# Moving the x1 spill from the Pool queue to the SP queue in two-tile pieces, with per-tile waits before the residual overwrites its source

A Trainium2 kernel in raw Bass, reviewed for correctness before it was run.

## The reference

~~~python
import numpy as np
import jax
import jax.numpy as jnp
def _softmax(x, axis=-1):
    return jax.nn.softmax(x, axis=axis)
def _gelu(x):
    return jax.nn.gelu(x, approximate=True)
def _silu(x):
    return jax.nn.silu(x)
def _sigmoid(x):
    return jax.nn.sigmoid(x)
def _layernorm(x, axis=-1, eps=1e-05):
    m = jnp.mean(x, axis=axis, keepdims=True)
    v = jnp.var(x, axis=axis, keepdims=True)
    return (x - m) / jnp.sqrt(v + eps)
def _scatter_add(tgt, idx, src, axis=0):
    return tgt.at[idx].add(src)
def _segment_sum(src, seg, n):
    return jax.ops.segment_sum(src, seg, n)
kernel_name = 'mk_adaln_d1_jaxref_r4_f242aa'
def setup_inputs(seed: int=0):
    np.random.seed(seed)
    _w = jnp.asarray
    def _L0_attn_setup():
        import jax, jax.numpy as jnp
        import numpy as np
        B, T, C, H = (4, 512, 256, 8)
        D = C // H
        def _rope_tables(t, d, base=10000.0):
            inv = 1.0 / base ** (jnp.arange(0, d, 2, dtype=jnp.float32) / d)
            freqs = jnp.outer(jnp.arange(t, dtype=jnp.float32), inv)
            cos = jnp.concatenate([jnp.cos(freqs)] * 2, axis=-1)
            sin = jnp.concatenate([jnp.sin(freqs)] * 2, axis=-1)
            return (cos, sin)
        def _apply_rope(x, cos, sin):
            d2 = x.shape[-1] // 2
            x1, x2 = (x[..., :d2], x[..., d2:])
            rot = jnp.concatenate([-x2, x1], axis=-1)
            return x * cos + rot * sin
        key = jax.random.key(seed)
        ks = jax.random.split(key, 8)
        x = jax.random.normal(ks[0], (B, T, C), jnp.float32)
        w = lambda k: jax.random.normal(k, (C, C), jnp.float32) * 0.02
        signs = np.array([[1 if i >> b & 1 else -1 for b in range(3)] for i in range(8)], np.float32)
        head_dirs = jnp.asarray(signs / np.sqrt(3.0))
        return {'x': x, 'Wq': w(ks[1]), 'Wk': w(ks[2]), 'Wv': w(ks[3]), 'Wo': w(ks[4]), 'ln_g': jnp.ones((C,), jnp.float32), 'ln_b': jnp.zeros((C,), jnp.float32), 'head_scales': jax.random.normal(ks[5], (H,), jnp.float32) * 0.1, 'head_dirs': head_dirs}
    _L0_attn_in = _L0_attn_setup()
    def _L0_ffn_setup():
        import jax, jax.numpy as jnp
        import numpy as np
        DIM = 256
        DEPTH = 2
        HEADS = 8
        DIM_HEAD = 64
        WINDOW = 128
        INNER = HEADS * DIM_HEAD
        HID = int(DIM * 4 * 2 / 3)
        B, N = (2, 2048)
        QK_SCALE = 8.0
        def shift_token(t):
            t1, t2 = jnp.split(t, 2, axis=-1)
            t2 = jnp.pad(t2, ((0, 0), (1, 0), (0, 0)))[:, :-1]
            return jnp.concatenate([t1, t2], axis=-1)
        def l2norm(t):
            return t / jnp.clip(jnp.linalg.norm(t, axis=-1, keepdims=True), 1e-12)
        def rotate_half(x):
            x1, x2 = jnp.split(x, 2, axis=-1)
            return jnp.concatenate([-x2, x1], axis=-1)
        def rotary_xpos(q, k):
            n = q.shape[-2]
            half_idx = jnp.arange(0, DIM_HEAD, 2, dtype=jnp.float32)
            inv_freq = 1.0 / 10000.0 ** (half_idx / DIM_HEAD)
            t = jnp.arange(n, dtype=jnp.float32)
            freqs = t[:, None] * inv_freq[None, :]
            freqs = jnp.concatenate([freqs, freqs], axis=-1)
            base = (half_idx + 0.4 * DIM_HEAD) / (1.4 * DIM_HEAD)
            power = (t - n // 2) / float(WINDOW // 2)
            scale = base[None, :] ** power[:, None]
            scale = jnp.concatenate([scale, scale], axis=-1)
            cos, sin = (jnp.cos(freqs), jnp.sin(freqs))
            q = q * cos * scale + rotate_half(q) * sin * scale
            k = k * cos / scale + rotate_half(k) * sin / scale
            return (q, k)
        def local_attention(q, k, v):
            b, h, n, d = q.shape
            w = n // WINDOW
            bq = q.reshape(b, h, w, WINDOW, d) * QK_SCALE
            bk = k.reshape(b, h, w, WINDOW, d)
            bv = v.reshape(b, h, w, WINDOW, d)
            def look_around(t):
                p = jnp.pad(t, ((0, 0), (0, 0), (1, 0), (0, 0), (0, 0)))
                return jnp.concatenate([p[:, :, :w], p[:, :, 1:]], axis=3)
            bk, bv = (look_around(bk), look_around(bv))
            bt = jnp.arange(n).reshape(w, WINDOW)
            btp = jnp.pad(bt, ((1, 0), (0, 0)), constant_values=-1)
            btk = jnp.concatenate([btp[:w], btp[1:]], axis=1)
            sim = jnp.einsum('bhwid,bhwjd->bhwij', bq, bk)
            i = bt[:, :, None]
            j = btk[:, None, :]
            mask = (i < j) | (i > j + WINDOW) | (j == -1)
            sim = jnp.where(mask, -jnp.finfo(sim.dtype).max, sim)
            attn = jax.nn.softmax(sim, axis=-1)
            out = jnp.einsum('bhwij,bhwjd->bhwid', attn, bv)
            return out.reshape(b, h, n, d)
        def _layer(x, wqkv, qs, ksc, wo, lg, lb, w1, b1, w2, b2):
            b, n, _ = x.shape
            h = shift_token(x)
            qkv = h @ wqkv
            q, k, v = jnp.split(qkv, 3, axis=-1)
            to_heads = lambda t: t.reshape(b, n, HEADS, DIM_HEAD).transpose(0, 2, 1, 3)
            q, k, v = (to_heads(q), to_heads(k), to_heads(v))
            q = l2norm(q) * qs
            k = l2norm(k) * ksc
            q, k = rotary_xpos(q, k)
            o = local_attention(q, k, v)
            o = o.transpose(0, 2, 1, 3).reshape(b, n, INNER)
            x = x + o @ wo
            h = shift_token(x)
            mu = h.mean(-1, keepdims=True)
            var = h.var(-1, keepdims=True)
            h = (h - mu) / jnp.sqrt(var + 1e-05) * lg + lb
            h = h @ w1 + b1
            a, g = jnp.split(h, 2, axis=-1)
            h = a * jax.nn.gelu(g, approximate=False)
            x = x + h @ w2 + b2
            return x
        key = jax.random.key(seed)
        ks = jax.random.split(key, 6)
        return {'x': jax.random.normal(ks[0], (B, N, DIM), jnp.float32), 'wqkv': jax.random.normal(ks[1], (DEPTH, DIM, 3 * INNER), jnp.float32) * 0.02, 'q_scale': jnp.ones((DEPTH, DIM_HEAD), jnp.float32), 'k_scale': jnp.ones((DEPTH, DIM_HEAD), jnp.float32), 'wo': jax.random.normal(ks[2], (DEPTH, INNER, DIM), jnp.float32) * 0.02, 'ln_g': jnp.ones((DEPTH, DIM), jnp.float32), 'ln_b': jnp.zeros((DEPTH, DIM), jnp.float32), 'w1': jax.random.normal(ks[3], (DEPTH, DIM, 2 * HID), jnp.float32) * 0.02, 'b1': jnp.zeros((DEPTH, 2 * HID), jnp.float32), 'w2': jax.random.normal(ks[4], (DEPTH, HID, DIM), jnp.float32) * 0.02, 'b2': jnp.zeros((DEPTH, DIM), jnp.float32)}
    _L0_ffn_in = _L0_ffn_setup()
    _L0_c = _w((lambda *s: np.random.randn(*s).astype(np.float32) * 0.05)(2, 256))
    _L0_wmod = _w((lambda *s: np.random.randn(*s).astype(np.float32) * 0.05)(256, 6 * 256) * 256 ** (-0.5))
    _d = {'L0_attn_x': _L0_attn_in['x'], 'L0_attn_Wq': _L0_attn_in['Wq'], 'L0_attn_Wk': _L0_attn_in['Wk'], 'L0_attn_Wv': _L0_attn_in['Wv'], 'L0_attn_Wo': _L0_attn_in['Wo'], 'L0_attn_ln_g': _L0_attn_in['ln_g'], 'L0_attn_ln_b': _L0_attn_in['ln_b'], 'L0_attn_head_scales': _L0_attn_in['head_scales'], 'L0_attn_head_dirs': _L0_attn_in['head_dirs'], 'L0_ffn_wqkv': _L0_ffn_in['wqkv'], 'L0_ffn_q_scale': _L0_ffn_in['q_scale'], 'L0_ffn_k_scale': _L0_ffn_in['k_scale'], 'L0_ffn_wo': _L0_ffn_in['wo'], 'L0_ffn_ln_g': _L0_ffn_in['ln_g'], 'L0_ffn_ln_b': _L0_ffn_in['ln_b'], 'L0_ffn_w1': _L0_ffn_in['w1'], 'L0_ffn_b1': _L0_ffn_in['b1'], 'L0_ffn_w2': _L0_ffn_in['w2'], 'L0_ffn_b2': _L0_ffn_in['b2'], 'L0_c': _L0_c, 'L0_wmod': _L0_wmod}
    _x0 = _d['L0_attn_x']
    _d['L0_attn_x'] = jax.random.normal(jax.random.fold_in(jax.random.key(seed), 1), (2, 2048, 256), dtype=_x0.dtype)
    del _x0
    return _d
def reference(L0_attn_x, L0_attn_Wq, L0_attn_Wk, L0_attn_Wv, L0_attn_Wo, L0_attn_ln_g, L0_attn_ln_b, L0_attn_head_scales, L0_attn_head_dirs, L0_ffn_wqkv, L0_ffn_q_scale, L0_ffn_k_scale, L0_ffn_wo, L0_ffn_ln_g, L0_ffn_ln_b, L0_ffn_w1, L0_ffn_b1, L0_ffn_w2, L0_ffn_b2, L0_c, L0_wmod):
    def _L0_attn_ref(x, Wq, Wk, Wv, Wo, ln_g, ln_b, head_scales, head_dirs):
        import jax, jax.numpy as jnp
        import numpy as np
        B, T, C, H = (4, 512, 256, 8)
        D = C // H
        def _rope_tables(t, d, base=10000.0):
            inv = 1.0 / base ** (jnp.arange(0, d, 2, dtype=jnp.float32) / d)
            freqs = jnp.outer(jnp.arange(t, dtype=jnp.float32), inv)
            cos = jnp.concatenate([jnp.cos(freqs)] * 2, axis=-1)
            sin = jnp.concatenate([jnp.sin(freqs)] * 2, axis=-1)
            return (cos, sin)
        def _apply_rope(x, cos, sin):
            d2 = x.shape[-1] // 2
            x1, x2 = (x[..., :d2], x[..., d2:])
            rot = jnp.concatenate([-x2, x1], axis=-1)
            return x * cos + rot * sin
        b, t, c = x.shape
        h = head_dirs.shape[0]
        d = c // h
        scale = 1.0 / jnp.sqrt(jnp.asarray(d, x.dtype))
        mu = jnp.mean(x, axis=-1, keepdims=True)
        var = jnp.mean((x - mu) ** 2, axis=-1, keepdims=True)
        xn = (x - mu) * jax.lax.rsqrt(var + 1e-05) * ln_g + ln_b
        q = (xn @ Wq.T).reshape(b, t, h, d).transpose(0, 2, 1, 3)
        k = (xn @ Wk.T).reshape(b, t, h, d).transpose(0, 2, 1, 3)
        v = (xn @ Wv.T).reshape(b, t, h, d).transpose(0, 2, 1, 3)
        cos, sin = _rope_tables(t, d)
        q = _apply_rope(q, cos, sin)
        k = _apply_rope(k, cos, sin)
        causal = jnp.tril(jnp.ones((t, t), bool))
        scores = jnp.einsum('bhqd,bhkd->bhqk', q, k) * scale
        scores = jnp.where(causal, scores, -jnp.inf)
        attn = jax.nn.softmax(scores, axis=-1)
        out = jnp.einsum('bhqk,bhkd->bhqd', attn, v)
        qp = jnp.einsum('bhtd,hd->bht', q[..., :3], head_dirs)
        kp = jnp.einsum('bhtd,hd->bht', k[..., :3], head_dirs)
        geo = qp[..., :, None] * kp[..., None, :]
        geo = jnp.where(causal, geo, -jnp.inf)
        geo_attn = jax.nn.softmax(geo, axis=-1)
        geo_out = jnp.einsum('bhqk,bhkd->bhqd', geo_attn, v)
        out = out + head_scales[None, :, None, None] * jax.lax.stop_gradient(geo_out - out)
        out = out.transpose(0, 2, 1, 3).reshape(b, t, c) @ Wo.T
        return x + out
    def _L0_ffn_ref(x, wqkv, q_scale, k_scale, wo, ln_g, ln_b, w1, b1, w2, b2):
        import jax, jax.numpy as jnp
        import numpy as np
        DIM = 256
        DEPTH = 2
        HEADS = 8
        DIM_HEAD = 64
        WINDOW = 128
        INNER = HEADS * DIM_HEAD
        HID = int(DIM * 4 * 2 / 3)
        B, N = (2, 2048)
        QK_SCALE = 8.0
        def shift_token(t):
            t1, t2 = jnp.split(t, 2, axis=-1)
            t2 = jnp.pad(t2, ((0, 0), (1, 0), (0, 0)))[:, :-1]
            return jnp.concatenate([t1, t2], axis=-1)
        def l2norm(t):
            return t / jnp.clip(jnp.linalg.norm(t, axis=-1, keepdims=True), 1e-12)
        def rotate_half(x):
            x1, x2 = jnp.split(x, 2, axis=-1)
            return jnp.concatenate([-x2, x1], axis=-1)
        def rotary_xpos(q, k):
            n = q.shape[-2]
            half_idx = jnp.arange(0, DIM_HEAD, 2, dtype=jnp.float32)
            inv_freq = 1.0 / 10000.0 ** (half_idx / DIM_HEAD)
            t = jnp.arange(n, dtype=jnp.float32)
            freqs = t[:, None] * inv_freq[None, :]
            freqs = jnp.concatenate([freqs, freqs], axis=-1)
            base = (half_idx + 0.4 * DIM_HEAD) / (1.4 * DIM_HEAD)
            power = (t - n // 2) / float(WINDOW // 2)
            scale = base[None, :] ** power[:, None]
            scale = jnp.concatenate([scale, scale], axis=-1)
            cos, sin = (jnp.cos(freqs), jnp.sin(freqs))
            q = q * cos * scale + rotate_half(q) * sin * scale
            k = k * cos / scale + rotate_half(k) * sin / scale
            return (q, k)
        def local_attention(q, k, v):
            b, h, n, d = q.shape
            w = n // WINDOW
            bq = q.reshape(b, h, w, WINDOW, d) * QK_SCALE
            bk = k.reshape(b, h, w, WINDOW, d)
            bv = v.reshape(b, h, w, WINDOW, d)
            def look_around(t):
                p = jnp.pad(t, ((0, 0), (0, 0), (1, 0), (0, 0), (0, 0)))
                return jnp.concatenate([p[:, :, :w], p[:, :, 1:]], axis=3)
            bk, bv = (look_around(bk), look_around(bv))
            bt = jnp.arange(n).reshape(w, WINDOW)
            btp = jnp.pad(bt, ((1, 0), (0, 0)), constant_values=-1)
            btk = jnp.concatenate([btp[:w], btp[1:]], axis=1)
            sim = jnp.einsum('bhwid,bhwjd->bhwij', bq, bk)
            i = bt[:, :, None]
            j = btk[:, None, :]
            mask = (i < j) | (i > j + WINDOW) | (j == -1)
            sim = jnp.where(mask, -jnp.finfo(sim.dtype).max, sim)
            attn = jax.nn.softmax(sim, axis=-1)
            out = jnp.einsum('bhwij,bhwjd->bhwid', attn, bv)
            return out.reshape(b, h, n, d)
        def _layer(x, wqkv, qs, ksc, wo, lg, lb, w1, b1, w2, b2):
            b, n, _ = x.shape
            h = shift_token(x)
            qkv = h @ wqkv
            q, k, v = jnp.split(qkv, 3, axis=-1)
            to_heads = lambda t: t.reshape(b, n, HEADS, DIM_HEAD).transpose(0, 2, 1, 3)
            q, k, v = (to_heads(q), to_heads(k), to_heads(v))
            q = l2norm(q) * qs
            k = l2norm(k) * ksc
            q, k = rotary_xpos(q, k)
            o = local_attention(q, k, v)
            o = o.transpose(0, 2, 1, 3).reshape(b, n, INNER)
            x = x + o @ wo
            h = shift_token(x)
            mu = h.mean(-1, keepdims=True)
            var = h.var(-1, keepdims=True)
            h = (h - mu) / jnp.sqrt(var + 1e-05) * lg + lb
            h = h @ w1 + b1
            a, g = jnp.split(h, 2, axis=-1)
            h = a * jax.nn.gelu(g, approximate=False)
            x = x + h @ w2 + b2
            return x
        for l in range(DEPTH):
            x = _layer(x, wqkv[l], q_scale[l], k_scale[l], wo[l], ln_g[l], ln_b[l], w1[l], b1[l], w2[l], b2[l])
        return x
    x = L0_attn_x
    mod = (_silu(L0_c) @ L0_wmod).reshape(L0_c.shape[0], 6, 1, -1)
    sa, ca, ga, sb, cb, gb = (mod[:, 0], mod[:, 1], mod[:, 2], mod[:, 3], mod[:, 4], mod[:, 5])
    ga = (2 * (ga >= 0) - 1) * jnp.maximum(jnp.abs(ga), 0.25)
    gb = (2 * (gb >= 0) - 1) * jnp.maximum(jnp.abs(gb), 0.25)
    h = _layernorm(x, axis=-1) * (1 + ca) + sa
    x = x + ga * _L0_attn_ref(h, L0_attn_Wq, L0_attn_Wk, L0_attn_Wv, L0_attn_Wo, L0_attn_ln_g, L0_attn_ln_b, L0_attn_head_scales, L0_attn_head_dirs)
    h = _layernorm(x, axis=-1) * (1 + cb) + sb
    x = x + gb * _L0_ffn_ref(h, L0_ffn_wqkv, L0_ffn_q_scale, L0_ffn_k_scale, L0_ffn_wo, L0_ffn_ln_g, L0_ffn_ln_b, L0_ffn_w1, L0_ffn_b1, L0_ffn_w2, L0_ffn_b2)
    return x
_drawn_inputs = setup_inputs
def setup_inputs(seed=0):
    import zlib
    import numpy as np
    out = dict(_drawn_inputs(seed))
    spreads = {'L0_attn_ln_g': (1.0, 0.6),
     'L0_attn_ln_b': (0.0, 0.8),
     'L0_ffn_q_scale': (1.0, 0.6),
     'L0_ffn_k_scale': (1.0, 0.6),
     'L0_ffn_ln_g': (1.0, 0.6),
     'L0_ffn_ln_b': (0.0, 0.8),
     'L0_ffn_b1': (0.0, 0.8),
     'L0_ffn_b2': (0.0, 0.8)}
    factors = {'L0_attn_Wq': 8.0,
     'L0_attn_Wk': 8.0,
     'L0_attn_Wv': 8.0,
     'L0_attn_Wo': 8.0,
     'L0_attn_head_scales': 8.0,
     'L0_attn_head_dirs': 8.0,
     'L0_ffn_wqkv': 7.671,
     'L0_ffn_wo': 7.507,
     'L0_ffn_w1': 4.941,
     'L0_ffn_w2': 4.928}
    for name, (base, spread) in spreads.items():
        noise = np.random.default_rng([zlib.crc32(name.encode()), seed]).standard_normal(out[name].shape)
        drawn = base * np.exp(spread * noise) if base else spread * noise
        out[name] = jnp.asarray(drawn.astype(out[name].dtype))
    for name, factor in factors.items():
        out[name] = (out[name] * factor).astype(out[name].dtype)
    return out
~~~

## The kernel before

This version passed the check below.

Parts that the change does not touch are left out, as marked.

~~~python
import math
from contextlib import ExitStack
import numpy as np
import concourse.bass as bass
from concourse import mybir
from concourse.bass import ds
F32 = mybir.dt.float32
F32R = mybir.dt.float32r
BF16 = mybir.dt.bfloat16
ALU = mybir.AluOpType
ACT = mybir.ActivationFunctionType
AX = mybir.AxisListType
P = 128
B, T, C = 2, 2048, 256
NT = T // P
TILES = B * NT
CC = C // P
GT = 4
GTOK = GT * P
GROUPS = TILES // GT
GPB = GROUPS // B
H, D = 8, 32
BH = B * H
EPS = 1e-5
NEG = -1e30
DEPTH, LD, HID = 2, 64, 682
INNER = H * LD
HC = (HID + P - 1) // P
HLAST = HID - (HC - 1) * P
HFULL, GATE_ROW = (HC - 1) * P, P // 2
UP = 2 * HFULL + GATE_ROW + HLAST
PIECE = 3 * INNER
W1_PIECE, W2_PIECE, PIECES = 0, CC, DEPTH * (2 * CC + 2)
PER_LAYER = 2 * CC + 2
WQKV_PIECE, WO_PIECE = CC + 1, 2 * CC + 1
START = 1
XS = NT + 1
# ... lines 38 to 46 left out
class Shared:
    def __init__(self, nc, ctx):
# ... lines 49 to 59 left out
        self.q_parts = nc.dram_tensor("q_parts", [2, BH, D, T], F32).ap()
        self.k_parts = nc.dram_tensor("k_parts", [2, BH, D, T], F32).ap()
        self.dots = nc.dram_tensor("dots", [2, BH, T], F32).ap()
        self.maxima = nc.dram_tensor("maxima", [BH, 2 * NT, P], F32).ap()
        self.geo = nc.dram_tensor("geo", [BH, 2, T], F32).ap()
        self.sums = nc.dram_tensor("sums", [BH, 2, T], F32).ap()
        self.shares = nc.dram_tensor("shares", [BH, 2, T], F32).ap()
        self.o_t = nc.dram_tensor("o_t", [B * GPB * H, D, GTOK], F32).ap()
        self.x1 = nc.dram_tensor("x1", [B * T, C], F32).ap()
        self.pieces = nc.dram_tensor("weight_parts", [2, BH - 1, P, PIECE], F32).ap()
def allocators(nc, ctx, sems, prefix=""):
    def sb(name, shape, dt=F32, side="left"):
        return ctx.enter_context(nc.sbuf_tensor(prefix + name, shape, dt, side=side))
    def ps(name, shape, dt=F32):
        return ctx.enter_context(nc.psum_tensor(prefix + name, shape, dt))
    def sem(name):
        return sems.enter_context(nc.semaphore(prefix + name))
    return sb, ps, sem
def prime(nc, sems, more=()):
    extra = dict(more)
    with nc.Block() as block:
        @block.sync
        def _(sp):
            for name, s in sems.items():
                sp.sem_inc(s, START + extra.get(name, 0))
def row_tiles(x):
    return x.rearrange("(t p) c -> p t c", p=P)
class FirstWeights:
# ... lines 88 to 95 left out
def setup_phase(nc, S, E, io):
    with ExitStack() as ctx:
# ... lines 98 to 109 left out
        EXP_DONE, WIDE_DONE, MOD_DONE = 1, 2, 3
# ... lines 111 to 177 left out
def qkv_phase(nc, S, E, io):
    with ExitStack() as ctx:
# ... lines 180 to 203 left out
        with nc.Block() as block:
# ... lines 205 to 220 left out
            def _(pool):
                with pool.Fori(0, GROUPS) as n:
                    pool.wait_ge(q["x_used"], n + START)
                    pool.dma_start(xin[:, :, :], row_tiles(io["x"])[:, ds(n * GT, GT), :]).then_inc(x_in, 16)
                    for k, (given, done) in enumerate((("var1", "rstd1"), ("var2", "rstd2"))):
                        pool.wait_ge(q[given], n + 1 + START)
                        pool.tensor_tensor(rstd[:, k, :], var[:, k, :], S.half[:, 0:GT], ALU.pow).then_inc(q[done], 1)
            @block.scalar
            def _(act):
                def inputs(n):
                    for k in range(CC):
                        act.wait_ge(q["xt_ready"], CC * n + k + 1 + START)
                        act.wait_ge(q["v_ready"], 2 * n + START)
                        act.activation(xnt[:, k, :], tp[:, k, :], ACT.Identity, bias=ln_b[:, k:k + 1],
                                       scale=ln_g[:, k:k + 1]).then_inc(q["xnt_ready"], 1)
                    act.activation(S.h1[:, ds(n * GT, GT), :], h_now[:, :, :], ACT.Copy).then_inc(q["h_kept"], 1)
                def group(n, more):
                    for u in range(4):
# ... lines 239 to 302 left out
            def _(dve):
                LINKS = 5
# ... lines 305 to 368 left out
PRIMES = (("l_p_done", P0), ("l_pv_done", P0), ("f_act_done", P0), ("f_act_lo", P0), ("p_x2_done", P0), ("p_x1_ready", P0), ("p_normed", P0))
class Projection:
    def __init__(self, nc, ctx, ahead, S, W, io):
# ... lines 372 to 382 left out
        self.q = {n: sem("p_" + n) for n in names}
    def x1(self, n):
        return self.S.h1[:, ds(n * GT, GT), :]
    def mod(self, n, s):
# ... lines 387 to 390 left out
    def fetch_x(self, sp, n, p):
        sp.dma_start(self.xin[p][:, :, :], row_tiles(self.io["x"])[:, ds(n * GT, GT), :]).then_inc(self.x_in[p], 16)
    def fetch_o(self, sp, n, p):
        for k in range(CC):
# ... lines 395 to 458 left out
    def gate(self, dve, first, end):
        q = self.q
        for n in range(first, end):
            dve.tensor_tensor(self.x1(n), self.x1(n), self.mod(n, 2), ALU.mult).then_inc(q["x_gated"], 1)
    def vector(self, dve):
        q = self.q
        def residual(n, p):
# ... lines 466 to 468 left out
            dve.wait_ge(q["x_gated"], GROUPS + START)
            dve.tensor_tensor(self.x1(n), self.x1(n), self.y_ps[:, p, :, :], ALU.add).then_inc(q["x1_ready"], 1)
            dve.wait_ge(q["x1_ready"], n + 1 + P0 + START)
            dve.memset(self.carrier[:, :], 0.0)
# ... lines 473 to 503 left out
def attention_phase(nc, S, io, ctx, values):
    NG = NT // GT
    A_TILES = [(it, c) for it in range(NT) for c in range(it // GT + 1)]
    NA = len(A_TILES)
    B_STEPS = [(g, j) for g in range(NG) for j in range(GT * g + GT)]
    NB = len(B_STEPS)
    BURSTS = NB // 2
    ROWS = 3 * D
    MAXROW, ALLROWS = ROWS, ROWS + 2
    PSLOTS, GSLOTS = 4, 4
    ABANKS, STBANKS = 3, 3
    HALF, VW = 2 * D, D + 1
    SETS = 2
    THIRDS = [slice(n * PIECE // 3, (n + 1) * PIECE // 3) for n in range(3)]
    HIGH_AFTER, LOW_AFTER = (28, 30, 32), BURSTS - 3
    PARTS = ((0, 2 * GT), (2 * GT, GT), (3 * GT, GT))
    ENDS = [max(x for x, (it, _) in enumerate(A_TILES) if it < first + n) for first, n in PARTS]
    OWN, OWN_FIRST = ENDS[1] + 1, NA - ENDS[1] - 1
# ... lines 522 to 525 left out
    FIRST_ITEMS = [(0, x) for x in range(ENDS[0] + 3)] + [(0, ("rows", 0))] + [(0, x) for x in range(ENDS[0] + 3, OWN)]
    ORDER = {item: n for n, item in enumerate(FIRST_ITEMS + [item for b in range(BH) for step in range(NB) for item in max_items(b, step)])}
# ... lines 528 to 559 left out
    SETUP, CHAIN = 2 * SETS + 1, 5
    LOAD, SENT, OUT = 16 * 6, 16 * 3, 16 * NG
    PROBS0, ST0, PV0, O0 = GSLOTS - 1, STBANKS - 1, PSLOTS - 1, 1
    values.close()
    W = later_buffers(nc, S, ctx)
# ... lines 565 to 570 left out
    with nc.Block() as block:
# ... lines 572 to 727 left out
        def _(pe):
            def maxima(a, x):
# ... lines 730 to 739 left out
                if x == 0:
                    pe.wait_ge(loads[s], a // SETS * LOAD + LOAD + START)
                width = min(GTOK, (it + 1) * P - c * GTOK)
                diag = c == it // GT
                ins = pe.matmul(slot[:, 0:width], q3[s][0:ROWS, it * P:(it + 1) * P], k3[s][0:ROWS, c * GTOK:c * GTOK + width], start=True, stop=not diag)
                if diag:
                    ins = pe.matmul(slot[:, width - P:width], S.ident_bf[:, :], mask_n[:, :], start=False, stop=True)
                ins.then_inc(q["a_ready"], 1)
            def scores(b, s, i):
                g, j = B_STEPS[i]
                off = max(0, j - GT * g) * P
                for part, (first, _) in enumerate(PARTS):
                    if j == 0 and g * GT == first:
                        pe.wait_ge(q["max_in"], 16 * (b * len(PARTS) + part + 1) + START)
                pe.wait_ge(q["st_used"], b * NB + i - STBANKS + 1 + ST0 + START)
                out = st_ps[:, (b * NB + i) % STBANKS, :]
                diag = j >= GT * g
                ins = pe.matmul(out[:, off:GTOK], k3[s][:, j * P:(j + 1) * P], q3[s][:, g * GTOK + off:(g + 1) * GTOK], start=True, stop=not diag)
                if diag:
                    ins = pe.matmul(out[:, off:off + P], S.ident_bf[:, :], mask_t[:, :], start=False, stop=True)
# ... lines 760 to 802 left out
        def _(act):
# ... lines 804 to 810 left out
            def turn(b, before, more):
                for s, (g, j) in enumerate(B_STEPS):
# ... lines 813 to 817 left out
                    act.activation(probs[:, s % PSLOTS, 1, off:GTOK], geo_x[:, s % GSLOTS, off:GTOK], ACT.Exp).then_inc(q["probs_ready"], 1)
                    if before and s == 2:
                        keep(b - 1, NG - 1)
                    for g0 in range(NG - 1):
                        if s == last_of_group[g0] + 3:
                            keep(b, g0)
                    if not more and s == 4:
                        act.wait_ge(q["values_in"], BH + START)
                        act.wait_ge(q["pv_done"], b * NB + PV0 + START)
                        W.load_local(act, S, io, 0)
                    if more and s in HIGH_AFTER:
                        piece_high(b, THIRDS[HIGH_AFTER.index(s)])
            act.wait_ge(q["kp_turned"], 1 + START)
# ... lines 831 to 837 left out
        def _(dve):
            def maxima(a, x):
                n = ORDER[a, x]
                dve.wait_ge(q["a_ready"], n + 1 + START)
                if isinstance(x, tuple):
                    part = x[1]
                    if a:
# ... lines 845 to 847 left out
                it, c = A_TILES[x]
                width = min(GTOK, (it + 1) * P - c * GTOK)
                dve.reduce_max(chunk_max[:, it, c:c + 1], a_ps[:, n % ABANKS, 0:width], AX.X).then_inc(q["a_used"], 1)
                if x in ENDS:
# ... lines 852 to 861 left out
            def exponents(b, i):
# ... lines 863 to 870 left out
                if j >= GT * g:
                    diagonals = b * NT + j + 1 + START
                    ins.then_inc(q["geo_link"], 1)
                    dve.wait_ge(q["geo_link"], diagonals)
                    ins = dve.tensor_tensor(out[:, off:off + P], out[:, off:off + P], later[:, :], ALU.min)
                ins.then_inc(q["geo_ready"], 1)
            def piece_low(k, n):
# ... lines 878 to 885 left out
            def turn(b, s, k, before, more):
                for p in range(BURSTS):
# ... lines 888 to 890 left out
                    for i in (2 * p + 2, 2 * p + 3):
                        if i < NB:
                            exponents(b, i)
                        elif more:
                            exponents(b + 1, i - NB)
                    if before and p == 11:
                        invert(b - 1)
                    if p == 5 and H <= b < H + GROUPS - 1:
                        stage.gate(dve, b - H, b - H + 1)
                    if more and p >= LOW_AFTER:
                        piece_low(b, p - LOW_AFTER)
            for s in range(SETS):
# ... lines 903 to 911 left out
            c.link(dve.tensor_tensor_scan(top, kp, kp, -3.0e38, ALU.max, ALU.max))
            c.link(dve.tensor_tensor_scan(low, kp, kp, 3.0e38, ALU.min, ALU.min))
            c.link(dve.scalar_tensor_tensor(top, qp, 0.0, top, ALU.is_ge, ALU.mult))
            c.link(dve.scalar_tensor_tensor(low, qp, 0.0, low, ALU.is_lt, ALU.mult))
# ... lines 916 to 935 left out
def layer_semaphores(S, sem):
    S.local = {n: sem("l_" + n) for n in (
        "w wo tables folded setup ht_low ht_ready ht_done k_ready q_ready v_ready sq_done norm_done inv_done rot_k rot_q q_sum k_sum k_done "
        "q_tr k_tr q_t_done k_t_done v_done s_ready top_done max_link p_done den_link pn_done pt_ready "
        "pt_done pv_done o_done y_ready y_read norm_link").split()}
    S.masks_in = sem("masks_in")
    S.local_in = [sem(f"l_h_in{k}") for k in range(2)]
# ... lines 943 to 969 left out
PAIRS = H // 2
KIN = INNER // P
SHIFT_DMAS = 3
# ... lines 973 to 977 left out
def later_buffers(nc, S, ctx):
    W = LayerWeights(nc, ctx)
    S.x2 = ctx.enter_context(nc.sbuf_tensor("x2", [P, B * XS, C], F32))
# ... lines 981 to 991 left out
def local_attention_phase(nc, S, W, io, layer):
    with ExitStack() as ctx:
        sb, ps, sem = allocators(nc, ctx, S.sems, f"local{layer}_")
        w, wo, table, scale = W.w, W.wo, W.table, W.scale
        mask_even = sb("mask_even", [P, NT // 2, 2 * P], BF16)
        mask_odd = sb("mask_odd", [P, 1, 2 * P], BF16)
        h = S.h_local
        ht = sb("ht", [P, 2, 2, CC, P], F32R)
        sq = sb("sq", [P, 2 * H, LD])
        norm2, inv = sb("norm2", [P, 2 * H]), sb("inv", [P, 2, 2 * H])
        rot_c, rot_s = sb("rot_c2", [P, 2, H, LD]), sb("rot_s2", [P, 2, H, LD])
        qk = sb("qk_nat", [P, 2, H, LD])
        q_t = sb("q_t", [P, PAIRS, P])
        k_t = sb("k_t", [P, PAIRS, 2, P])
        v = sb("v_ring", [P, 2, INNER])
        top, bias = sb("top2", [P, H]), sb("bias2", [P, H])
        den, rden = sb("den", [P, H]), sb("rden", [P, H])
        probs = sb("probs2", [P, H, 2 * P])
        pt = sb("pt", [P, 2, 4, P])
        o_t = sb("o_t2", [P, PAIRS, P])
        in_ps = ps("in_ps", [P, 3, 512])
        pt_ps = ps("pt_ps", [P, 2, 512])
        s_ps = ps("s_ps", [P, 2, 512])
        o_ps = ps("o_ps2", [P, 512])
        q, h_in = S.local, S.local_in
        def at(t):
            return layer * TILES + t
        LAST = TILES - 1
        def tiles(eng, body):
            body(0, 0, 3)
            body(1, 1, 3)
            with eng.Fori(1, TILES // 2 - 2) as i:
                for p in range(2):
                    body(2 * i + p, p, 3, first=False)
            for t in range(LAST - 3, LAST + 1):
                body(t, t % 2, LAST - t)
        with nc.Block() as block:
            @block.sync
            def _(sp):
                with sp.Fori(1, TILES // 2) as i:
                    for p in range(2):
                        sp.wait_ge(q["ht_ready"], at(2 * i + p) - 1 + START)
                        load_tile(sp, S, 2 * i + p, p)
                for p in range(2):
                    sp.wait_ge(q["y_read"], at((p + 1) * GT) + START)
                    load_group(sp, S, p, p)
            PARTS = ((0, 0), (0, 1), (1, 0))
            @block.tensor
            def _(pe):
                def make_input(u, p):
                    pe.wait_ge(h_in[p], 16 * SHIFT_DMAS * (at(u) // 2 + 1) + START)
                    for k in range(CC):
                        last = pe.transpose(in_ps[:, 1, k * P:(k + 1) * P], h[:, p, k * P:(k + 1) * P], S.ident[:, :])
                    last.then_inc(q["ht_ready"], 1)
                def make_later_input(u, p, after_output=True):
                    pe.wait_ge(q["sq_done"], at(u) - 1 + START)
                    if after_output:
                        pe.wait_ge(q["y_read"], at(u) - 3 + START)
                    make_input(u, p)
                def make_product(j, p, signal):
                    steps = [(k, parts) for k in range(CC) for parts in PARTS]
                    for i, (k, (a, b)) in enumerate(steps):
                        last = pe.matmul(in_ps[:, j, :], ht[:, p, a, k, :], w[:, b, k, j * INNER:(j + 1) * INNER], start=i == 0, stop=i == len(steps) - 1)
                    last.then_inc(signal, 1)
                def make_keys(u, p, inputs=2):
                    pe.wait_ge(q["ht_low"], at(u) + inputs + START)
                    if inputs == 1:
                        pe.wait_ge(q["y_read"], at(u) - 2 + START)
                    make_product(1, p, q["k_ready"])
                def make_queries(u, p):
                    pe.wait_ge(q["ht_low"], at(u) + 1 + START)
                    pe.wait_ge(q["sq_done"], at(u) + START)
                    make_product(0, p, q["q_ready"])
                def make_values(u, p):
                    pe.wait_ge(q["v_done"], at(u) + START)
                    make_product(2, p, q["v_ready"])
                def transpose_rows(g, bank, signal):
                    for x in range(PAIRS):
                        last = pe.transpose(pt_ps[:, bank, x * P:(x + 1) * P], qk[:, g, 2 * x:2 * x + 2, :].rearrange("p h d -> p (h d)"), S.ident[:, :])
                    last.then_inc(signal, 1)
                def transpose_keys(u):
                    pe.wait_ge(q["k_done"], at(u) + 1 + START)
                    transpose_rows(1, 0, q["k_tr"])
# ... lines 1075 to 1077 left out
                def scores(t, p, half):
                    pe.wait_ge(q["p_done"], 4 * at(t) + 2 * half + P0 + START)
                    mask = mask_odd[:, :, :] if p else mask_even[:, ds(t // 2 % (NT // 2), 1), :]
                    for a in range(2):
                        pe.matmul(s_ps[:, a, :].rearrange("p (x n) -> p x n", x=2), S.ident_bf[:, :], mask.to_broadcast([P, 2, 2 * P]), start=True, stop=False)
# ... lines 1083 to 1091 left out
                def transpose_probs(t, x, more):
# ... lines 1093 to 1095 left out
                    elif more:
                        pe.wait_ge(q[("k_t_done", "q_t_done")[x - 2]], at(t) + 2 + START)
                    else:
                        pe.wait_ge(q["pt_done"], 4 * at(t) + x - 2 + 1 + START)
                    for a in range(2):
# ... lines 1101 to 1120 left out
                def tile(t, p, more, first=True):
                    begins = first and t == 0
                    scores(t, p, 0)
                    if not begins:
                        weigh(t - 1, 2)
                        weigh(t - 1, 3)
                    if more >= 2:
                        make_queries(t + 2, p)
                    if not begins:
                        project(t - 1, more)
                    scores(t, p, 1)
# ... lines 1132 to 1136 left out
                    if more == 3:
                        make_later_input(t + 3, 1 - p, not begins)
                    if more:
                        transpose_keys(t + 1)
# ... lines 1141 to 1162 left out
                tiles(pe, tile)
                weigh(LAST, 2)
                weigh(LAST, 3)
                project(LAST, 0)
            @block.scalar
            def _(act):
# ... lines 1169 to 1203 left out
                def tile(t, p, more, first=True):
                    begins = first and t == 0
                    if more:
                        make_squares(t + 1)
                    if not begins:
                        copy_output(t - 1)
                    exponentials(t, p, 0)
                    exponentials(t, p, 1)
                    if not begins:
                        make_values(t, p)
                    copy_probs(t, 0)
# ... lines 1215 to 1233 left out
                tiles(act, tile)
                copy_output(LAST)
            @block.vector
            def _(dve):
# ... lines 1238 to 1256 left out
                def make_norms(u):
                    dve.wait_ge(q["sq_done"], at(u) + 1 + START)
                    dve.wait_ge(q["inv_done"], at(u) + START)
                    dve.tensor_reduce(norm2[:, :], sq[:, :, :], AX.X, ALU.add).then_inc(q["norm_link"], 1)
                    dve.wait_ge(q["norm_link"], at(u) + 1 + START)
                    dve.tensor_scalar(norm2[:, :], norm2[:, :], 1e-24, None, ALU.max).then_inc(q["norm_done"], 1)
                def make_keys(u, p):
                    dve.wait_ge(q["k_sum"], at(u) + 1 + START)
                    dve.wait_ge(q["inv_done"], at(u) + 1 + START)
                    dve.tensor_tensor(qk[:, 1, :, :], qk[:, 1, :, :], inv[:, p, H:2 * H].unsqueeze(2).to_broadcast([P, H, LD]), ALU.mult).then_inc(q["k_done"], 1)
                def maxima(t, p, half):
                    dve.wait_ge(q["s_ready"], 2 * at(t) + half + 1 + START)
                    hs = slice(4 * half, 4 * half + 4)
                    dve.tensor_reduce(top[:, hs].rearrange("p (x a) -> p x a", x=2), s_ps[:, :, :].rearrange("p a (x n) -> p x a n", x=2), AX.X, ALU.max).then_inc(q["max_link"], 1)
                    dve.wait_ge(q["max_link"], 2 * at(t) + half + 1 + START)
                    if half == 0:
                        dve.wait_ge(q["inv_done"], at(t) + 1 + START)
                    dve.scalar_tensor_tensor(bias[:, hs], top[:, hs], -1.0, inv[:, p, hs], ALU.mult, ALU.mult).then_inc(q["top_done"], 1)
                def normalise(t, x):
                    dve.wait_ge(q["p_done"], 4 * at(t) + x + 1 + P0 + START)
                    dve.reciprocal(rden[:, 2 * x:2 * x + 2], den[:, 2 * x:2 * x + 2]).then_inc(q["den_link"], 1)
                    dve.wait_ge(q["den_link"], 4 * at(t) + x + 1 + START)
                    for hd in (2 * x, 2 * x + 1):
                        last = dve.tensor_scalar(probs[:, hd, :], probs[:, hd, :], rden[:, hd:hd + 1], None, ALU.mult)
                    last.then_inc(q["pn_done"], 1)
                def residual(t):
                    dve.wait_ge(q["y_ready"], at(t) + 1 + START)
                    here = ds(slot(t), 1)
                    dve.tensor_tensor(S.x3[:, here, :], in_ps[:, 1:2, 0:C], S.x2[:, here, :], ALU.add).then_inc(q["y_read"], 1)
                def tile(t, p, more, first=True):
                    begins = first and t == 0
                    maxima(t, p, 0)
                    if more:
                        make_norms(t + 1)
                    normalise(t, 0)
                    normalise(t, 1)
                    if layer == 0 and first and t == 1:
                        dve.wait_ge(S.x1_out, 16 * GROUPS)
                        dve.memset(S.x3[:, 0, :], 0.0)
                        dve.memset(S.x3[:, XS, :], 0.0)
                    if not begins:
                        residual(t - 1)
                    maxima(t, p, 1)
                    if more:
                        make_keys(t + 1, 1 - p)
                    if more >= 2:
                        rotate_queries(t + 2)
                    normalise(t, 2)
                    if more == 3:
                        make_low_input(t + 3, 1 - p)
                    normalise(t, 3)
                    if more >= 2:
                        rotate_keys(t + 2)
                make_low_input(0, 0)
                make_low_input(1, 1)
                dve.memset(k_t[:, :, 1, :], 0.0).then_inc(q["setup"], 1)
                dve.memset(v[:, 1, :], 0.0).then_inc(q["setup"], 1)
                dve.wait_ge(q["folded"], 4 * (layer + 1) + START)
                dve.wait_ge(q["setup"], 2 * (layer + 1) + START)
                rotate_keys(0)
                rotate_queries(0)
                make_norms(0)
                make_low_input(2, 0)
                rotate_keys(1)
                make_keys(0, 0)
                rotate_queries(1)
                tiles(dve, tile)
                residual(LAST)
            @block.gpsimd
            def _(pool):
                def add_keys(u):
                    pool.wait_ge(q["rot_k"], at(u) + 1 + START)
                    pool.wait_ge(q["k_tr"], at(u) + START)
                    pool.tensor_tensor(qk[:, 1, :, :], rot_c[:, 1, :, :], rot_s[:, 1, :, :], ALU.add).then_inc(q["k_sum"], 1)
                def add_queries(u):
                    pool.wait_ge(q["rot_q"], at(u) + 1 + START)
                    pool.wait_ge(q["q_tr"], at(u) + START)
                    pool.tensor_tensor(qk[:, 0, :, :], rot_c[:, 0, :, :], rot_s[:, 0, :, :], ALU.add).then_inc(q["q_sum"], 1)
                def invert(u, p, after_tile=True):
                    pool.wait_ge(q["norm_done"], at(u) + 1 + START)
                    if after_tile:
                        pool.wait_ge(q["p_done"], 4 * at(u) - 4 + P0 + START)
                    pool.tensor_tensor(inv[:, p, :], norm2[:, :], S.half[:, :], ALU.pow).then_inc(q["inv_done"], 1)
                def tile(t, p):
                    invert(t + 1, 1 - p)
                    add_queries(t + 2)
                    add_keys(t + 2)
                pool.dma_start(mask_even[:, :, :], io["mask_even"].rearrange("m p n -> p m n")).then_inc(S.masks_in, 16)
                pool.dma_start(mask_odd[:, :, :], io["mask_odd"].rearrange("m p n -> p m n")).then_inc(S.masks_in, 16)
                if layer == 0:
                    for n in range(GROUPS):
                        pool.dma_start(row_tiles(S.x1)[:, ds(n * GT, GT), :], S.h1[:, ds(n * GT, GT), :]).then_inc(S.x1_out, 16)
                add_keys(0)
                add_queries(0)
                invert(0, 0, False)
                add_keys(1)
                add_queries(1)
                with pool.Fori(0, TILES // 2 - 1) as i:
                    for p in range(2):
                        tile(2 * i + p, p)
                invert(LAST, 1)
                if layer == 0:
                    pool.wait_ge(S.x1_out, 16 * GROUPS)
def feed_forward_phase(nc, S, W, io, layer, out):
    with ExitStack() as ctx:
        sb, ps, sem = allocators(nc, ctx, S.sems, f"ff{layer}_")
        w1 = W.w1
        w2 = sb("w2", [P, 2, HC, C], F32R)
        b1, b2, lg, lb = W.b1, W.b2, W.lg, W.lb
        h = S.h_ff
        hn = sb("hn_ff", [P, GT, C])
        stats, mv, rstd = sb("stats3", [P, GT, 1, 6]), sb("mv3", [P, GT, 2]), sb("rstd3", [P, GT])
        carrier = sb("carrier3", [P, 1])
        ht = hn[:, :, :].rearrange("p t c -> p (t c)").rearrange("p (k n) -> p k n", k=CC)
        ht_parts = sb("ht_parts", [P, 2, CC, GTOK], F32R)
        gate = sb("gate", [P, 2, GTOK])
        act_t = sb("act_t", [P, 2, HC, GTOK], F32R)
        tr_ps = ps("tr_ps3", [P, CC, 512])
        ag_ps = ps("ag_ps", [P, 2, 2, 512])
        y_ps = ps("y_ps3", [P, GT, C])
        q = S.ff
        if out is not None:
            x1 = W.table[:, 0, :, :].rearrange("p t d -> p (t d)").rearrange("p (g c) -> p g c", g=GT)
            x1_in, out_link, out_ready, out_sent = sem("x1_in"), sem("out_link"), sem("out_ready"), sem("out_sent")
        def at(n):
            return layer * GROUPS + n
        LAST = GROUPS - 1
        ROWS = [P] * (HC - 1) + [HLAST]
        PARTS = ((0, 0), (0, 1), (1, 0))
        def gate_rows(x):
            return (slice(0, P), 1) if x < HC - 1 else (slice(GATE_ROW, GATE_ROW + HLAST), 0)
        with nc.Block() as block:
            @block.sync
            def _(sp):
                first = layer * PER_LAYER
                for part in range(2):
                    sp.dma_start(w2[:, part, :, :].rearrange("p k n -> p (k n)").bitcast(F32), S.pieces[part, ds(first + W2_PIECE, 1)].rearrange("o p n -> p (o n)")).then_inc(q["w"], 16)
                def send(n):
                    sp.wait_ge(out_ready, n + 1)
                    sp.dma_start(row_tiles(out)[:, ds(n * GT, GT), :], S.x2[:, ds(slot(n * GT), GT), :]).then_inc(out_sent, 16)
                with sp.Fori(1, GROUPS // 2) as i:
                    for p in range(2):
                        n = 2 * i + p
                        sp.wait_ge(q["h_used"], at(n) - 1 + START)
                        load_group(sp, S, n, p)
                        if out is not None:
                            send(n - 2)
                if out is None:
                    sp.wait_ge(q["y_done"], at(1) + START)
                    load_tile(sp, S, 0, 0)
                    load_tile(sp, S, 1, 1)
                if out is not None:
                    send(LAST - 1)
                    send(LAST)
                    sp.wait_ge(out_sent, 16 * GROUPS)
            W1_ALL, W2_ALL = 16 * 6, 16 * 2
            @block.tensor
            def _(pe):
# ... lines 1415 to 1421 left out
                def up(n):
                    pe.wait_ge(q["lo_done"], CC * at(n) + CC + START)
                    for x in range(HC):
                        pe.wait_ge(q["act_done"], at(n) * HC + x - 1 + P0 + START)
                        for half in range(2 if x < HC - 1 else 1):
                            c0, rows = (half * HFULL + x * P, P) if x < HC - 1 else (2 * HFULL, GATE_ROW + HLAST)
                            steps = [(k, parts) for k in range(CC) for parts in PARTS]
                            for i, (k, (a, b)) in enumerate(steps):
# ... lines 1430 to 1432 left out
                def down(n):
                    pe.wait_ge(q["w"], W2_ALL * (layer + 1) + START)
                    pe.wait_ge(q["y_link"], at(n) + START)
                    for t in range(GT):
                        for x in range(HC):
                            if t == 0:
                                pe.wait_ge(q["act_lo"], at(n) * HC + x + 1 + P0 + START)
                            for i, (a, b) in enumerate(PARTS):
                                last = pe.matmul(y_ps[:, t, :], act_t[:, a, x, t * P:(t + 1) * P], w2[:, b, x, :],
                                                 start=(x, i) == (0, 0), stop=x == HC - 1 and i == len(PARTS) - 1)
                    last.then_inc(q["y_ready"], 1)
                pe.wait_ge(q["w1"], W1_ALL * (layer + 1) + START)
                transposed(0)
                with pe.Fori(0, LAST) as n:
                    up(n)
                    transposed(n + 1)
                    down(n)
                up(LAST)
                down(LAST)
            @block.scalar
            def _(act):
# ... lines 1454 to 1476 left out
                if layer + 1 < DEPTH:
                    W.load_local(act, S, io, layer + 1)
                with act.Fori(0, LAST) as n:
                    gates(n)
                    normed(n + 1)
                gates(LAST)
            @block.gpsimd
            def _(pool):
# ... lines 1485 to 1487 left out
                def fetch(n):
                    pool.dma_start(x1[:, :, :], row_tiles(S.x1)[:, ds(n * GT, GT), :]).then_inc(x1_in, 16)
                scale(0)
                scale(1)
                if out is not None:
                    fetch(0)
                with pool.Fori(2, GROUPS) as n:
                    scale(n)
                    if out is not None:
                        pool.wait_ge(out_ready, n - 1)
                        fetch(n - 1)
                if out is not None:
                    pool.wait_ge(out_ready, LAST)
                    fetch(LAST)
            @block.vector
            def _(dve):
# ... lines 1504 to 1530 left out
                def residual(n):
# ... lines 1532 to 1535 left out
                    dve.tensor_tensor(S.x2[:, here, :], S.x2[:, here, :], S.x3[:, here, :], ALU.add).then_inc(q["y_done"], 1)
                    if out is not None:
                        dve.wait_ge(q["y_done"], at(n) + 1 + START)
                        dve.tensor_tensor(S.x2[:, here, :], S.x2[:, here, :],
                                          S.mod[:, 5, ds(n // GPB, 1), :].to_broadcast([P, GT, C]), ALU.mult).then_inc(out_link, 1)
                        dve.wait_ge(out_link, n + 1)
                        dve.wait_ge(x1_in, 16 * n + 16)
                        dve.tensor_tensor(S.x2[:, here, :], S.x2[:, here, :], x1[:, :, :], ALU.add).then_inc(out_ready, 1)
                def group(n, p, more):
                    for x in range(HC):
                        gated(n, x)
                        if x:
                            low_part(n, x - 1)
                        if more and x == 0:
                            statistics(n + 1, 1 - p)
                        if more and x == 2:
                            norm(n + 1, 1 - p)
                    low_part(n, HC - 1)
# ... lines 1554 to 1561 left out
                with dve.Fori(0, GROUPS // 2 - 1) as i:
                    for p in range(2):
                        group(2 * i + p, p, True)
                group(LAST - 1, 0, True)
                if layer + 1 < DEPTH:
                    fold_scales(dve, S, W, layer + 1)
                group(LAST, 1, False)
def program(nc, io, out):
    with ExitStack() as ctx:
        S = Shared(nc, ctx)
        values = ExitStack()
        S.v = values.enter_context(nc.sbuf_tensor("values", [P, TILES, H, D], F32))
        with ExitStack() as first:
            E = FirstWeights(nc, first, S)
            setup_phase(nc, S, E, io)
            qkv_phase(nc, S, E, io)
        W = attention_phase(nc, S, io, ctx, values)
        for layer in range(DEPTH):
            local_attention_phase(nc, S, W, io, layer)
            feed_forward_phase(nc, S, W, io, layer, out if layer == DEPTH - 1 else None)
def rope_tables():
    inv = (np.float32(1.0) / np.float32(10000.0) ** (np.arange(0, D, 2, dtype=np.float32) / np.float32(D))).astype(np.float32)
# ... lines 1584 to 1586 left out
    return (np.ascontiguousarray(np.tile(t.T, (P // D, 1)).astype(np.float32)) for t in (cos, sin))
# ... lines 1588 to 1600 left out
def host_arrays(x):
# ... lines 1602 to 1646 left out
    own, before, none = later, np.ascontiguousarray(np.where(np.arange(P)[None, :] < np.arange(P)[:, None], NEG, 0.0)), np.full((P, P), NEG)
    even = np.stack([np.concatenate([own, before if m else none], 1) for m in range(NT // 2)])
    a["mask_even"], a["mask_odd"] = even.astype(np.float32), np.concatenate([before, own], 1)[None].astype(np.float32)
    return {k: np.ascontiguousarray(v) for k, v in a.items()}
def kernel(**inputs):
# ... lines 1652 to 1655 left out
    io = {k: nc.dram_tensor("in_" + k, a.shape, mybir.dt.from_np(a.dtype), kind="ExternalInput").ap() for k, a in arrays.items()}
    out = nc.dram_tensor("out", (B * T, C), F32, kind="ExternalOutput").ap()
# ... lines 1658 to 1661 left out
~~~

## The change

In the first local-attention layer, the copy of `S.h1` to DRAM `S.x1` moves from eight Pool DMAs to sixteen SP DMAs of two tiles each, interleaved with the tile loads. VectorE then no longer waits for the whole copy before its first residual. Each tile waits only for the pieces it is about to overwrite, with `t // 2 + 2` pieces as the threshold. The two zero rows of `S.x3` are cleared at tile 28, when the whole copy is out, and SP loads the first feed-forward groups after that.

~~~diff
--- before.py
+++ after.py
@@ -1027,15 +1027,23 @@
                 body(t, t % 2, LAST - t)
         with nc.Block() as block:
             @block.sync
             def _(sp):
+                def send_x1(k):
+                    sp.dma_start(row_tiles(S.x1)[:, ds(2 * k, 2), :], S.h1[:, ds(2 * k, 2), :]).then_inc(S.x1_out, 16)
+                if layer == 0:
+                    send_x1(0)
                 with sp.Fori(1, TILES // 2) as i:
                     for p in range(2):
                         sp.wait_ge(q["ht_ready"], at(2 * i + p) - 1 + START)
                         load_tile(sp, S, 2 * i + p, p)
+                    if layer == 0:
+                        send_x1(i)
+                sp.wait_ge(q["y_read"], at(LAST - 3) + START)
                 for p in range(2):
-                    sp.wait_ge(q["y_read"], at((p + 1) * GT) + START)
                     load_group(sp, S, p, p)
+                if layer == 0:
+                    sp.wait_ge(S.x1_out, 16 * (TILES // 2))
             PARTS = ((0, 0), (0, 1), (1, 0))
             @block.tensor
             def _(pe):
                 def make_input(u, p):
@@ -1289,10 +1297,12 @@
                     if more:
                         make_norms(t + 1)
                     normalise(t, 0)
                     normalise(t, 1)
-                    if layer == 0 and first and t == 1:
-                        dve.wait_ge(S.x1_out, 16 * GROUPS)
+                    if layer == 0 and not begins:
+                        out = t // 2 + 2
+                        dve.wait_ge(S.x1_out, 16 * (min(out, TILES // 2) if isinstance(t, int) else out))
+                    if layer == 0 and isinstance(t, int) and t == LAST - 3:
                         dve.memset(S.x3[:, 0, :], 0.0)
                         dve.memset(S.x3[:, XS, :], 0.0)
                     if not begins:
                         residual(t - 1)
@@ -1342,11 +1352,8 @@
                     add_queries(t + 2)
                     add_keys(t + 2)
                 pool.dma_start(mask_even[:, :, :], io["mask_even"].rearrange("m p n -> p m n")).then_inc(S.masks_in, 16)
                 pool.dma_start(mask_odd[:, :, :], io["mask_odd"].rearrange("m p n -> p m n")).then_inc(S.masks_in, 16)
-                if layer == 0:
-                    for n in range(GROUPS):
-                        pool.dma_start(row_tiles(S.x1)[:, ds(n * GT, GT), :], S.h1[:, ds(n * GT, GT), :]).then_inc(S.x1_out, 16)
                 add_keys(0)
                 add_queries(0)
                 invert(0, 0, False)
                 add_keys(1)
@@ -1354,10 +1361,8 @@
                 with pool.Fori(0, TILES // 2 - 1) as i:
                     for p in range(2):
                         tile(2 * i + p, p)
                 invert(LAST, 1)
-                if layer == 0:
-                    pool.wait_ge(S.x1_out, 16 * GROUPS)
 def feed_forward_phase(nc, S, W, io, layer, out):
     with ExitStack() as ctx:
         sb, ps, sem = allocators(nc, ctx, S.sems, f"ff{layer}_")
         w1 = W.w1
~~~

## The check

The check is the build for the chip, then a run in the instruction-level simulator with its race detector on. The run must end, and the outputs must be finite and agree with the reference within bounds. The ways it can end:

A. it passes
B. a data race: two accesses to the same memory (SBUF, PSUM or DRAM) that nothing orders, a PSUM bank conflict among them
C. a semaphore race: a wait that different increments can meet, or an increment or clear that is not ordered with a wait and can change what the wait sees
D. deadlock or hang: instructions wait on each other for ever, whether the build finds the cycle, the simulator stops, or the run times out
E. NaN or inf turns up in an output or on the way
F. wrong values: finite, but they differ from the reference by more than the check allows
G. a read of memory that was never written or still holds another tile's data, or an access out of bounds
H. the build refuses the kernel: no space, an operand or instruction that the hardware rules do not allow, or a check of the builder such as low-precision accumulation
I. the chip stops the program with an error

## The review, before the run

**Overlap of h1 and x3.** The definitions are left out, but the old wait before the memsets implies that `S.x3` shares memory with `S.h1`. At tile t, `residual(t - 1)` writes slot t in batch 0 and slot t+1 in batch 1. If h1 starts at slot 0, the highest h1 tile touched is t+1. The wait covers pieces 0 to t//2+1, which is tiles up to 2(t//2)+3, at least t+2. The coverage is enough if the count identifies the pieces.

**Counts.** `send_x1(0)` plus i = 1..15 gives 16 DMAs and a total of 256. The dynamic trips t = 2..27 ask for at most 16·15. Tiles 28 to 31 are capped at 256. SP's final wait is 256. All are reachable.

**Deadlock.** Piece t//2+1 needs `ht_ready` up to input t+1 at most. PE makes that input in its tile t-2, behind `residual(t - 3)`. That precedes DVE's wait at t, so there is no cycle.

**Zero rows.** The memsets run at t = 28 after the 256 wait. `residual(27)` follows on the same engine and raises `y_read` to `28 + START`. SP waits `at(LAST - 3) + START` before `load_group`. Signalling only the last of several DVE instructions is already relied on in `normalise`. Safe.

**x1 read back.** Both SP and DVE wait for all 256 in layer 0, and Pool fetches only in the last feed-forward phase. Safe. The reads of h1 at phase start are as unguarded on SP as they were on Pool, so they rest on the same block boundary.

**Indices and shapes.** `ds(2 * k, 2)` with a loop value resembles the existing SP `send`, and `t // 2` on a loop value is already used on PE. No numerics change.

**Identity of increments on `S.x1_out`: least trust.** The old code waited only for the full total. The new code waits at intermediate values of one semaphore, and SP never waits for one piece before issuing the next. The Trainium skill's page "DMA: Bandwidth & Descriptors" says completion is not FIFO per issuing engine, and that a later DMA's early increments can fill an earlier one's count. An intermediate wait is therefore sound only if no further piece can have been issued before the counted pieces are complete.

- Even t = 2m ≥ 2: the threshold is m+2 pieces. Piece m+2 needs `ht_ready` for input 2m+3 = t+3. PE makes it under `y_read >= at(u) - 3`, which is `residual(t - 1)`, after DVE's wait. Exactly the needed pieces can be outstanding. Safe.
- Odd t ≥ 3: the same threshold as the tile before, already observed. Safe.
- t = 1: the threshold is 2 pieces, or 32. Piece 2 follows `load_tile(5)`, which needs four `ht_ready` increments, for inputs 0 to 3. Input 3 is made in PE tile 0 by `make_later_input(t + 3, 1 - p, not begins)`. There `not begins` is False, so the `y_read` wait is skipped. PE does this before the tile 1 scores that DVE needs to reach its wait. By the waits on `S.x1_out` alone: Pieces 0, 1 and 2 can all be in flight, offering 48 increments to a wait for 32.

At t = 1, the count alone does not prove that piece 0 has finished reading tile 1 when `residual(0)` writes slot 1. A threshold of three pieces there would have been exact and free of deadlock. A detector that treats DMA completions as unordered will object at this wait.

The rest of the kernel avoids this pattern in the visible code. It uses `h_in[p]`, `x_in[p]` and `loads[s]`, one semaphore per slot, or waits for totals. That suggests the rule is enforced. The change passes if the detector takes DMAs of one queue as completing in order.

Chances: A 29%, B 8%, C 56%, D 2%, E 1%, F 1%, G 1%, H 1%, I 1%.

Forecast: C.

## The result

The version failed with a semaphore race.

~~~text
SemaphoreRace: DVE (I-17351) waits for semaphore $238 p_x1_out >= 32, which can be met by SP (I-15911) (incremented it to 32) and also by SP (I-15911) (incremented it to 48): on hardware the wait may pass after either.
~~~

## The repair

A later version passed the same check. Against the failing version:

~~~diff
--- before.py
+++ after.py
@@ -1031,18 +1031,19 @@
                 def send_x1(k):
                     sp.dma_start(row_tiles(S.x1)[:, ds(2 * k, 2), :], S.h1[:, ds(2 * k, 2), :]).then_inc(S.x1_out, 16)
                 if layer == 0:
                     send_x1(0)
                 with sp.Fori(1, TILES // 2) as i:
                     for p in range(2):
                         sp.wait_ge(q["ht_ready"], at(2 * i + p) - 1 + START)
                         load_tile(sp, S, 2 * i + p, p)
                     if layer == 0:
+                        sp.wait_ge(S.x1_out, 16 * i)
                         send_x1(i)
                 sp.wait_ge(q["y_read"], at(LAST - 3) + START)
                 for p in range(2):
                     load_group(sp, S, p, p)
                 if layer == 0:
                     sp.wait_ge(S.x1_out, 16 * (TILES // 2))
             PARTS = ((0, 0), (0, 1), (1, 0))
             @block.tensor
             def _(pe):
~~~

## Why

**The wait that failed.** The message names a DVE wait for `p_x1_out >= 32`. In the change that wait is `dve.wait_ge(S.x1_out, 16 * (min(out, TILES // 2) if isinstance(t, int) else out))` with `out = t // 2 + 2`. A value of 32 needs `out` = 2. Tile 0 is excluded by `not begins`, so only t = 1 qualifies.

**The two increments.** SP issues `send_x1(0)` before its loop, which takes the semaphore to 16. The `send_x1(i)` inside `Fori(1, TILES // 2)` is one instruction that runs on every trip. Its trip i = 1 takes the count to 32 and its trip i = 2 takes it to 48. That is why the message names I-15911 twice.

**Why piece 2 can already be in flight at t = 1:**

1. On trip i = 2, SP sends piece 2 after `load_tile` of tile 5. That load waits for `at(5) - 1 + START`, which is four `ht_ready` increments in layer 0, for inputs 0 to 3.
2. PE makes input 3 in its tile 0 with `make_later_input(t + 3, 1 - p, not begins)`. There `not begins` is False, so the `y_read` wait is skipped.
3. DVE reaches its wait in tile 1 only after `maxima(t, p, 0)`, whose scores PE issues after its tile 0.

Nothing therefore holds piece 2 back until DVE has passed its wait, and SP waited for no piece before sending the next. Three DMAs could add up to 48 increments towards a wait for 32. The count does not show that pieces 0 and 1 are complete.

The version before had only waits for the full total, `16 * GROUPS`. A wait for the total of everything ever issued has one meaning.

**The repair.** Its single line is `sp.wait_ge(S.x1_out, 16 * i)` before `send_x1(i)`. At that point exactly pieces 0 to i-1 have been issued, so 16·i is a full total and SP's own wait is unambiguous. Piece i can add to the count only after all earlier pieces have landed. DVE's wait for 32 can then pass only once pieces 0 and 1 are complete, and every higher threshold has the same meaning.

This cures the fault rather than hiding it: at most one piece is in flight, and DVE's waits are unchanged. SP waits only for its own earlier DMA, so no new cycle arises. The cost is that SP waits before each send in the loop until the previous piece is done. No timing is shown.

The moved memsets, SP's `y_read` wait before `load_group` and its final wait are the same in both versions. They have nothing to do with the fault.

**What stays open.** A single report is shown, so the run does not itself say whether later DVE waits would have been reported. By the code they are ordered. For even t = 2m, piece m+2 needs input t+3, which PE makes only after `residual(t - 1)`, behind DVE's wait. For odd t from 3 the threshold is the one already passed at the tile before. On that reading, a threshold of three pieces at t = 1 would also be sound (not run). The making of inputs 0 to 2 lies in lines left out, but DVE's `make_low_input` order agrees with it.

## On a chip

The wait may pass early there too: the Trainium skill's page "DMA: Bandwidth & Descriptors" says each of up to 16 engines adds its own increment, and that with two DMAs in flight on one semaphore a later one's early completions can satisfy the wait meant for an earlier one. Here the wait for 32 could then pass while a lagging engine still reads piece 1, but `residual(0)` writes only slot 1, which belongs to piece 0. This rests on that page and on the overlap of `S.x3` with `S.h1`, whose definition is left out; no run shows damage.

## The review in hindsight

The review was right, down to the tile, the threshold and the third piece. The deciding step was to ask, for each intermediate wait, which further piece could already have been issued, instead of stopping at "The coverage is enough if the count identifies the pieces." Following `make_later_input(t + 3, 1 - p, not begins)` for t = 0 showed that PE makes input 3 in its first tile without waiting for any of DVE's residuals. The result "Pieces 0, 1 and 2 can all be in flight, offering 48 increments to a wait for 32" went one piece too far: the message names only the increments to 32 and 48, those of pieces 1 and 2.

One weakness is that 29% was left for a pass, on the thought that a detector might take DMAs of one queue as completing in order. The review had itself cited the page that denies such an order on the chip, though the page does not say how the detector treats it. Its suggested threshold of three pieces is a different remedy from the repair that passed, and is not run.

## What to carry to other kernels

When one wait for a total is split into waits for part of it, check for each threshold whether another DMA on the same semaphore can be issued before the transfers that the threshold counts are complete. If it can, the count no longer tells which transfers are complete, even when they come from one queue in order. Work the first trips out separately, because guards that are skipped at the start can remove the ordering that the steady state has. In this kernel, waiting for the full count of the earlier pieces before issuing the next one restored the meaning of the count, and one semaphore per in-flight slot is the skill page's general rule.
